# A change to a kernel

A Trainium2 kernel in Tile for eight cores. Each change is traced through the code before it is run; then its result is given, and at the end why.

## The inputs

From the reference program:

~~~python
kernel_name = 'mk_macaron_d1_jaxref_r8_32f7de'
~~~

The reference program's inputs, by name, type and shape, before any split over the cores:

~~~text
L0_attn_x: bfloat16 [8, 512, 128]
L0_attn_q_w: bfloat16 [128, 128]
L0_attn_q_b: bfloat16 [128]
L0_attn_kv_w: bfloat16 [128, 256]
L0_attn_kv_b: bfloat16 [256]
L0_attn_o_w: bfloat16 [128, 128]
L0_attn_o_b: bfloat16 [128]
L0_ffn_ln_gamma: bfloat16 [128]
L0_ffn_ln_beta: bfloat16 [128]
L0_ffn_abel_w: bfloat16 [128, 128]
L0_ffn_abel_b: bfloat16 [128]
L0_ffn_moe_gate_w: bfloat16 [128, 8]
L0_ffn_moe_gate_b: bfloat16 [8]
L0_ffn_ew1: bfloat16 [8, 128, 256]
L0_ffn_eb1: bfloat16 [8, 256]
L0_ffn_ew2: bfloat16 [8, 256, 128]
L0_ffn_eb2: bfloat16 [8, 128]
L0_ffn_gens: bfloat16 [3, 128, 128]
L0_ffn_gc_w: bfloat16 [256, 1]
L0_ffn_gc_b: bfloat16 [1]
~~~

## The kernel

This version passes the check below.

~~~python
import heapq
import math
import ml_dtypes
import numpy as np
from concourse import bass, mybir
F32 = mybir.dt.float32
BF = mybir.dt.bfloat16
HF = mybir.dt.float16
AF = mybir.ActivationFunctionType
ALU = mybir.AluOpType
AX = mybir.AxisListType
P = 128
T = 512
NT = 4
NH = 16
HD = 8
E = 8
EPS = 1e-5
SQ = 4
_S177 = math.sqrt(177.0)
X3 = 2.0 / 3.0
X1 = X3 * (1 + _S177) / 88
X2 = X3 * (1 + _S177) / 352
X4 = (-271 + 29 * _S177) / (315 * X3)
X5 = 11 * (-1 + _S177) / (1260 * X3)
X6 = 11 * (-9 + _S177) / (5040 * X3)
X7 = (89 - _S177) / (5040 * X3 * X3)
Y2 = (857 - 58 * _S177) / 630
def input_shard_spec():
    return {"L0_attn_x": (("core_a", "core_b", "hbm"), None, None)}
class K:
    pass
def _consts():
    k = np.arange(P)
    ca = np.zeros((P, 2 * P), np.float16)
    ca[:, 0:P] = np.eye(P)
    ca[:, P:] = k[:, None] <= k[None, :]
    t = np.arange(T)
    cb = np.zeros((19, 3, 512), np.float32)
    cb[0:3, 0] = np.stack([np.ones(T), (t // 16) * 16, t % 16])
    for i in range(16):
        cb[3 + i, 0] = (t % 256) // 16 == i
    slope = np.arange(1, NH + 1) / NH
    cq = cb[:, 1].reshape(19, NH, 32)
    ck = cb[:, 2].reshape(19, NH, 32)
    cq[0, :, 10] = slope
    cq[0, :, 11] = slope
    cq[1, :, 8] = -1
    cq[2, :, 9] = -1
    ck[0, :, 8] = slope
    ck[0, :, 9] = slope
    ck[1, :, 10] = 1
    ck[2, :, 11] = 1
    for i in range(16):
        cq[3 + i, :, 12 + i] = 1
        ck[3 + i, :, 12:12 + i] = -30000.0
    return ca, cb.reshape(19, 1536).astype(np.float16)
def kernel(tc, ins, outs):
    with tc.sbuf_pool(name="w", bufs=1) as wp, tc.sbuf_pool(name="act", bufs=1) as ap, \
         tc.sbuf_pool(name="rot", bufs=2) as rp, tc.psum_pool(name="ps", bufs=1) as pp:
        _Kernel(tc, ins, outs, wp, ap, rp, pp).build()
class _Kernel:
    def __init__(self, tc, ins, outs, wp, ap, rp, pp):
        self.tc, self.nc, self.out = tc, tc.nc, outs[0]
        self.I = {k[3:]: v for k, v in ins.items()}
        self.wp, self.ap, self.rp, self.pp = wp, ap, rp, pp
        self.ev, self.parked, self.now = {}, {}, 0.0
    def m(self, shape, dt, name):
        return self.pp.tile(shape, dt, name=name, tag="m", bufs=4)
    def s(self, shape, dt, name):
        return self.pp.tile(shape, dt, name=name, tag="s", bufs=2)
    def fire(self, name):
        self.ev[name] = self.now
        for i, g in self.parked.pop(name, []):
            heapq.heappush(self.heap, (self.now, i, g))
    def run(self, stages):
        self.heap = [(t, i, g) for i, (t, g) in enumerate(stages)]
        heapq.heapify(self.heap)
        while self.heap:
            t, i, g = heapq.heappop(self.heap)
            self.now = t
            v = next(g, None)
            if v is None:
                continue
            if isinstance(v, str):
                if v in self.ev:
                    heapq.heappush(self.heap, (max(t, self.ev[v]), i, g))
                else:
                    self.parked.setdefault(v, []).append((i, g))
            else:
                heapq.heappush(self.heap, (t + v, i, g))
        assert not self.parked, list(self.parked)
    def gelu(self, **kw):
        self.nc.scalar.activation(func=AF.Gelu, **kw)
    def exp(self, **kw):
        self.nc.scalar.activation(func=AF.Exp, **kw)
    def loads(self):
        nc, I, wp = self.nc, self.I, self.wp
        row = lambda a: a.rearrange("(o p) -> o p", o=1)
        ca_np, cb_np = _consts()
        wt = lambda shape, name, dt=BF: wp.tile(shape, dt, name=name)
        self.x = x = self.ap.tile([P, 2, 2, P], BF, name="x")
        xr = I["attn_x"][0].rearrange("(h p t) c -> p h t c", h=2, t=2)
        ca = wt([P, 2 * P], "ca", HF)
        self.ew1, self.ew2 = ew1, ew2 = wt([P, E, 2 * P], "ew1"), wt([P, E, 2, P], "ew2")
        self.brow = brow = wt([1, 3 * P + 32], "brow")
        gw, gens = wt([P, E], "gw"), wt([P, 3, P], "gens")
        self.gcab, self.gcb = gcab, gcb = wt([P, P], "gcab"), wt([P, 1], "gcb")
        self.eb2, self.abw = eb2, abw = wt([E, P], "eb2"), wt([P, P], "abw")
        rows, erow = wt([4, P], "rows"), wt([E, P, 2], "erow")
        warm = wp.tile([P, 1], F32, name="warm")
        nc.vector.memset(warm[:], 0.0)
        nc.scalar.activation(out=warm[:], in_=warm[:], func=AF.Gelu)
        self.dum = wt([P, P], "dum")
        nc.vector.memset(self.dum[:], 0.0)
        self.ones = ones = wp.tile([1, P], BF, name="ones")
        nc.vector.memset(ones[:], 1.0)
        self.mhalf = wp.tile([P, NT], F32, name="mhalf")
        nc.vector.memset(self.mhalf[:], -0.5)
        idx = nc.vector.partition_id() % 3
        w1 = lambda a, b: nc.sync.dma_start(out=ew1[:, a:b], in_=I["ffn_ew1"][a:b].rearrange("e p h -> p e h"))
        w2 = lambda a, b: nc.sync.dma_start(out=ew2[:, a:b], in_=I["ffn_ew2"][a:b].rearrange("e (p c) d -> p e c d", c=2))
        nc.sync.dma_start(out=x[:, 0], in_=xr[:, 0])
        nc.sync.dma_start(out=ca[:], in_=nc.inline_tensor(ca_np, "ca_c")[:, :])
        nc.gpsimd.dma_start(out=rows[0:1, :], in_=row(I["ffn_ln_gamma"]))
        nc.gpsimd.dma_start(out=rows[1:2, :], in_=row(I["ffn_ln_beta"]))
        nc.gpsimd.dma_start(out=rows[2:4, :], in_=I["ffn_gc_w"].rearrange("(c p) o -> (c o) p", p=P))
        self.gbb = gbb = wt([P, E], "gbb")
        nc.gpsimd.dma_start(out=gbb[:], in_=row(I["ffn_moe_gate_b"]).broadcast_to([P, E]))
        nc.sync.dma_start(out=gens[:], in_=I["ffn_gens"].rearrange("n p c -> p n c"))
        nc.sync.dma_start(out=erow[:], in_=I["ffn_eb1"].rearrange("e (p c) -> e p c", c=2))
        w1(0, 2)
        nc.sync.dma_start(out=gw[:], in_=I["ffn_moe_gate_w"][:, :])
        nc.sync.dma_start(out=x[:, 1], in_=xr[:, 1])
        w2(0, 2)
        w1(2, 4)
        nc.sync.dma_start(out=eb2[:], in_=I["ffn_eb2"][:, :])
        w2(2, 4)
        w1(4, 8)
        w2(4, 8)
        sd = nc.sync.dma_start
        sd(out=abw[:], in_=I["ffn_abel_w"][:, :])
        sd(out=brow[:, 0:P], in_=row(I["ffn_abel_b"]))
        sd(out=gcab[:], in_=I["ffn_gc_w"][0:P].rearrange("p o -> o p").broadcast_to([P, P]))
        sd(out=gcb[:], in_=row(I["ffn_gc_b"]).broadcast_to([P, 1]))
        self.qw, self.kvw, self.ow = qw, kvw, ow = wt([P, P], "qw"), wt([P, 2 * P], "kvw"), wt([P, P], "ow")
        self.cb, self.qbr = cb, qbr = wt([19, 3, 512], "cb", HF), wt([1, 2, P], "qbr")
        sd(out=qw[:], in_=I["attn_q_w"][:, :])
        sd(out=kvw[:], in_=I["attn_kv_w"][:, :])
        sd(out=cb[:].rearrange("p a b -> p (a b)"), in_=nc.inline_tensor(cb_np, "cb_c")[:, :])
        sd(out=qbr[:, 0, :], in_=row(I["attn_q_b"]))
        sd(out=qbr[:, 1, :], in_=row(I["attn_kv_b"][0:P]))
        sd(out=brow[:, P + 32:2 * P + 32], in_=row(I["attn_kv_b"][P:2 * P]))
        sd(out=ow[:], in_=I["attn_o_w"][:, :])
        sd(out=brow[:, 2 * P + 32:3 * P + 32], in_=row(I["attn_o_b"]))
        self.identb = ca[:, 0:P]
        self.idx, self.gens = idx, gens
        self.ident = wp.tile([P, P], F32, name="ident")
        nc.gpsimd.tensor_copy(out=self.ident[:], in_=self.identb)
        self.cols = wp.tile([P, 20], F32, name="cols")
        self.gw32 = wp.tile([P, E], F32, name="gw32")
        self.tri = wp.tile([P, P], BF, name="tri")
        self.erow, self.rows, self.gw, self.ca = erow, rows, gw, ca
        self.Rb = wp.tile([P, P + 1], HF, name="Rb")
    def cols_stage(self):
        nc = self.nc
        yield 0.0
        ct = self.m([P, 20], F32, "ct")
        for c in range(2):
            nc.tensor.matmul(ct[:, 8 * c:8 * c + 8], lhsT=self.erow[:, :, c], rhs=self.identb[0:E, 0:E], start=True, stop=True)
        nc.tensor.matmul(ct[:, 16:20], lhsT=self.rows[:], rhs=self.identb[0:4, 0:4], start=True, stop=True)
        nc.scalar.copy(out=self.cols[:], in_=ct[:])
        nc.scalar.copy(out=self.gw32[:], in_=self.gw[:])
    def attn_consts(self):
        nc, wp = self.nc, self.wp
        yield 0.0
        nc.gpsimd.tensor_copy(out=self.tri[:], in_=self.ca[:, P:2 * P])
        sc = 1.0 / math.sqrt(HD)
        self.qwp = wp.tile([P, NH, 32], HF, name="qwp")
        self.kwp = wp.tile([P, NH, 32], HF, name="kwp")
        self.vaug = self.ap.tile([P, NT, NH, 16], HF, name="vaug")
        nc.gpsimd.memset(self.qwp[:], 0.0)
        nc.gpsimd.memset(self.kwp[:], 0.0)
        nc.gpsimd.memset(self.vaug[:], 1.0)
        hd = lambda a: a.rearrange("p (h d) -> p h d", d=HD)
        self.crhs = self.cb[:, 0, :]
        self.cq = self.cb[:, 1, :].rearrange("p (h d) -> p h d", d=32)
        self.ck = self.cb[:, 2, :].rearrange("p (h d) -> p h d", d=32)
        nc.gpsimd.tensor_scalar(out=self.qwp[:, :, 0:HD], in0=hd(self.qw[:]), scalar1=sc, scalar2=0.0, op0=ALU.mult, op1=ALU.add)
        nc.gpsimd.tensor_copy(out=self.kwp[:, :, 0:HD], in_=hd(self.kvw[:, 0:P]))
        nc.gpsimd.tensor_scalar(out=self.cq[0:1, :, 0:HD], in0=hd(self.qbr[:, 0, :]), scalar1=sc, scalar2=0.0, op0=ALU.mult, op1=ALU.add)
        nc.gpsimd.tensor_copy(out=self.ck[0:1, :, 0:HD], in_=hd(self.qbr[:, 1, :]))
    def expm(self):
        nc, wp, tc = self.nc, self.wp, self.tc
        yield 0.0
        g = wp.tile([P, 2, P], F32, name="g32")
        nc.vector.tensor_scalar(out=g[:, 0, :], in0=self.gens[:, bass.ds(self.idx, 1), :].rearrange("p o c -> p (o c)"),
                                scalar1=2.0 ** -SQ, scalar2=None, op0=ALU.mult)
        tp = self.m([P, P], F32, "ext")
        nc.tensor.transpose(tp[:], g[:, 0, :], self.ident[:])
        yield 0.3
        nc.scalar.copy(out=g[:, 1, :], in_=tp[:])
        def prod(l, r):
            ps = self.m([P, 2, P], F32, "exps")
            nc.tensor.matmul(ps[:, 0, :], lhsT=l[:, 1, :], rhs=r[:, 0, :], start=True, stop=True)
            nc.tensor.matmul(ps[:, 1, :], lhsT=r[:, 0, :], rhs=l[:, 1, :], start=True, stop=True)
            return ps
        t2 = lambda n: wp.tile([P, 2, P], F32, name=n)
        stt = nc.vector.scalar_tensor_tensor
        rA, tA = t2("ex_rA"), t2("ex_tA")
        u, a2, l, r, t0 = t2("ex_u"), t2("ex_a2"), t2("ex_l"), t2("ex_r"), t2("ex_t")
        yield 0.3
        a2p = prod(g, g)
        yield 0.7
        nc.scalar.copy(out=a2[:], in_=a2p[:])
        stt(out=u[:], in0=a2p[:], scalar=X2 / X1, in1=g[:], op0=ALU.mult, op1=ALU.add)
        i4 = wp.tile([P, P], F32, name="ex_i4")
        nc.gpsimd.tensor_scalar(out=i4[:], in0=self.ident[:], scalar1=X4, scalar2=0.0, op0=ALU.mult, op1=ALU.add)
        nc.gpsimd.tensor_scalar(out=rA[:], in0=g[:], scalar1=X5, scalar2=0.0, op0=ALU.mult, op1=ALU.add)
        for k in range(2):
            nc.gpsimd.tensor_tensor(out=rA[:, k, :], in0=rA[:, k, :], in1=i4[:], op=ALU.add)
        yield 0.5
        a4p = prod(a2, u)
        l0 = t2("ex_l0")
        nc.gpsimd.tensor_scalar(out=l0[:], in0=a2[:], scalar1=X3, scalar2=0.0, op0=ALU.mult, op1=ALU.add)
        stt(out=rA[:], in0=a2[:], scalar=X6, in1=rA[:], op0=ALU.mult, op1=ALU.add)
        yield 0.7
        stt(out=l[:], in0=a4p[:], scalar=X1, in1=l0[:], op0=ALU.mult, op1=ALU.add)
        stt(out=r[:], in0=a4p[:], scalar=X7 * X1, in1=rA[:], op0=ALU.mult, op1=ALU.add)
        for k in range(2):
            nc.gpsimd.tensor_tensor(out=tA[:, k, :], in0=g[:, k, :], in1=self.ident[:], op=ALU.add)
        yield 0.8
        a8p = prod(l, r)
        stt(out=tA[:], in0=a2[:], scalar=Y2, in1=tA[:], op0=ALU.mult, op1=ALU.add)
        yield 0.7
        nc.vector.tensor_tensor(out=t0[:], in0=a8p[:], in1=tA[:], op=ALU.add)
        cur = t0
        for s_ in range(SQ - 1):
            yield 0.4
            ps = prod(cur, cur)
            yield 0.6
            cur = t2("ex_s%d" % s_)
            nc.scalar.copy(out=cur[:, 0, :], in_=ps[:, 0, :])
            nc.vector.tensor_copy(out=cur[:, 1, :], in_=ps[:, 1, :])
        yield 0.4
        ps = prod(cur, cur)
        yield 0.6
        send = wp.tile([P, P], F32, name="ex_send")
        nc.vector.tensor_copy(out=send[:], in_=ps[:, bass.ds((2 - self.idx) // 2, 1), :].rearrange("p o c -> p (o c)"))
        yield 0.3
        allE = wp.tile([P, 8, P], F32, name="allE")
        with tc.collective(replica_groups=[list(range(8))], shared_outs=[allE[:]], sems=1) as cc:
            (recv,) = cc.sems
            cc.remote_dma_broadcast_einops(allE[:], send[:], remote_sem=recv, repeat="R p f -> S p R f")
            cc.wait_inc(recv, 16, acquire=[allE[:]])
        yield 4.4
        vps = self.m([P, P], F32, "vps")
        nc.tensor.matmul(vps[:], lhsT=allE[:, 1, :], rhs=allE[:, 0, :], start=True, stop=True)
        yield 0.5
        v = wp.tile([P, P], F32, name="ex_v")
        nc.vector.tensor_copy(out=v[:], in_=vps[:])
        yield 0.3
        rps = self.m([P, 2, P], F32, "rps")
        nc.tensor.matmul(rps[:, 1, :], lhsT=allE[:, 2, :], rhs=v[:], start=True, stop=True)
        nc.tensor.matmul(rps[:, 0, :], lhsT=v[:], rhs=allE[:, 2, :], start=True, stop=True)
        yield 0.5
        rT = wp.tile([P, P], F32, name="rT")
        nc.vector.tensor_copy(out=rT[:], in_=rps[:, 1, :])
        nc.scalar.copy(out=self.Rb[:, 0:P], in_=rps[:, 0, :])
        yield 0.3
        rg = self.m([P, 1], F32, "rg")
        nc.tensor.matmul(rg[:], lhsT=rT[:], rhs=self.cols[:, 19:20], start=True, stop=True)
        nc.vector.tensor_copy(out=self.Rb[:, P:P + 1], in_=rg[:])
        yield 0.4
        self.fire("R")
    def stats(self, xin):
        nc = self.nc
        mv = self.rp.tile([P, 2, 2], F32, name="mv", bufs=4)
        st = self.rp.tile([P, 2, 6], F32, name="st", bufs=3)
        for t in range(2):
            nc.vector.bn_stats(out=st[:, t, :], in_=xin[:, t, :])
        for t in range(2):
            nc.vector.bn_aggr(out=mv[:, t, :], in_=st[:, t, :])
        return mv
    def rsqrt_affine(self, mv, a, b, name):
        nc = self.nc
        v = self.rp.tile([P, 2], F32, name="v_" + name)
        r = self.rp.tile([P, 2], F32, name="r_" + name)
        nc.vector.tensor_scalar(out=v[:], in0=mv[:, :, 1], scalar1=a, scalar2=b, op0=ALU.mult, op1=ALU.add)
        nc.gpsimd.tensor_tensor(out=r[:], in0=v[:], in1=self.mhalf[:, 0:2], op=ALU.pow)
        return r
    def ffn_tiles(self, nt, n):
        ap = self.ap
        F = K()
        F.nt, F.n = nt, n
        F.xnT = ap.tile([P, nt, P], HF, name="xnT" + n)
        F.xnf = ap.tile([P, nt, P], F32, name="xnf" + n)
        F.w = ap.tile([P, nt, E], F32, name="wgt" + n)
        F.wb = ap.tile([P, nt, E], HF, name="wb" + n)
        F.base = ap.tile([P, nt, P], F32, name="base" + n)
        F.ab = ap.tile([P, nt, P], HF, name="ab" + n)
        F.agl = ap.tile([P, nt], F32, name="agl" + n)
        F.ms = ap.tile([P, nt, P], HF, name="ms" + n)
        F.mv = {}
        return F
    def ffn_norm(self, F, xin, t0, act, ev):
        nc, rp = self.nc, self.rp
        yield 0.0
        F.mv[t0] = mv = self.stats(xin)
        rr = self.rsqrt_affine(mv, 1.0 + EPS, EPS * EPS, "rr")
        yield 1.7
        z = rp.tile([P, 2, P], F32, name="zf")
        zt = self.m([P, 2, P], F32, "zt")
        for t in range(2):
            nc.vector.tensor_scalar(out=z[:, t, :], in0=xin[:, t, :], scalar1=mv[:, t, 0:1], scalar2=rr[:, t:t + 1],
                                    op0=ALU.subtract, op1=ALU.mult)
            nc.tensor.transpose(zt[:, t, :], z[:, t, :], self.ident[:])
        yield 0.9
        g, b = self.cols[:, 16:17], self.cols[:, 17:18]
        xnT, xnf = F.xnT[:, t0:t0 + 2], F.xnf[:, t0:t0 + 2]
        nc.vector.tensor_scalar(out=xnf, in0=zt[:], scalar1=g, scalar2=b, op0=ALU.mult, op1=ALU.add)
        if act:
            nc.scalar.activation(out=xnT, in_=zt[:], func=AF.Identity, scale=g, bias=b)
        else:
            nc.vector.tensor_scalar(out=xnT, in0=zt[:], scalar1=g, scalar2=b, op0=ALU.mult, op1=ALU.add)
        yield 0.5
        self.fire(ev)
    def ffn_base(self, F, xin, t0):
        nc, rp = self.nc, self.rp
        yield 0.0
        mv = F.mv[t0]
        r = self.rsqrt_affine(mv, 1.0, EPS, "r")
        ca = rp.tile([P, 2], F32, name="ca_")
        cb = rp.tile([P, 2], F32, name="cb_")
        nc.gpsimd.tensor_scalar(out=ca[:], in0=r[:], scalar1=0.5, scalar2=1.0, op0=ALU.mult, op1=ALU.add)
        nc.gpsimd.tensor_tensor(out=cb[:], in0=r[:], in1=mv[:, :, 0], op=ALU.mult)
        nc.gpsimd.tensor_scalar(out=cb[:], in0=cb[:], scalar1=-0.5, scalar2=0.0, op0=ALU.mult, op1=ALU.add)
        for t in range(2):
            yield 1.0
            nc.gpsimd.tensor_scalar(out=F.base[:, t0 + t, :], in0=xin[:, t, :], scalar1=ca[:, t:t + 1], scalar2=cb[:, t:t + 1],
                                    op0=ALU.mult, op1=ALU.add)
    def ffn_gate(self, F, evs, done):
        nc, rp, nt = self.nc, self.rp, F.nt
        yield 0.0
        lg = self.m([P, nt, E], F32, "lg")
        for h in range(nt // 2):
            yield evs[h]
            for t in range(2 * h, 2 * h + 2):
                nc.tensor.matmul(lg[:, t, :], lhsT=F.xnf[:, t, :], rhs=self.gw32[:], start=True, stop=True)
        yield 0.4
        l = rp.tile([P, nt, E], F32, name="l%d" % nt)
        nc.vector.tensor_tensor(out=l[:], in0=lg[:], in1=self.gbb[:].unsqueeze(1).to_broadcast([P, nt, E]), op=ALU.add)
        m8 = rp.tile([P, nt, 8], F32, name="m8%d" % nt)
        for t in range(nt):
            nc.vector.max(out=m8[:, t, :], in_=l[:, t, :])
        th = rp.tile([P, nt], F32, name="th%d" % nt)
        w2 = rp.tile([P, nt], F32, name="w2%d" % nt)
        nc.vector.tensor_tensor(out=th[:], in0=m8[:, :, 0], in1=m8[:, :, 1], op=ALU.subtract)
        nc.scalar.activation(out=th[:], in_=th[:], func=AF.Tanh, scale=0.5)
        yield 0.6
        w = F.w
        wa = rp.tile([P, nt, E], F32, name="wa%d" % nt)
        bc = lambda a: a.to_broadcast([P, nt, E])
        tt = nc.vector.tensor_tensor
        tt(out=wa[:], in0=l[:], in1=bc(m8[:, :, 0:1]), op=ALU.is_ge)
        tt(out=w[:], in0=l[:], in1=bc(m8[:, :, 1:2]), op=ALU.is_ge)
        nc.vector.tensor_scalar(out=w2[:], in0=th[:], scalar1=-0.5, scalar2=0.5, op0=ALU.mult, op1=ALU.add)
        tt(out=wa[:], in0=wa[:], in1=bc(th[:].unsqueeze(2)), op=ALU.mult)
        tt(out=w[:], in0=w[:], in1=bc(w2[:].unsqueeze(2)), op=ALU.mult)
        tt(out=w[:], in0=w[:], in1=wa[:], op=ALU.add)
        nc.vector.tensor_copy(out=F.wb[:], in_=w[:])
        yield 0.8
        self.fire(done)
    def ffn_experts(self, F, start, after, gate, done):
        nc, rp, nt = self.nc, self.rp, F.nt
        K_ = 4 // nt
        W = nt * P
        yield start
        if after:
            yield after
        xn = F.xnT[:].rearrange("p t c -> p (t c)")
        hs, ps = [], []
        def hid(u):
            hp = self.s([P, K_, 2, W], F32, "hp")
            h = rp.tile([P, K_, 2, W], HF, name="h", bufs=3)
            for k in range(K_):
                e = K_ * u + k
                for c in range(2):
                    nc.tensor.matmul(hp[:, k, c, :], lhsT=self.ew1[:, e, :].rearrange("p (j c) -> p c j", c=2)[:, c, :], rhs=xn,
                                     start=True, stop=True)
            for k in range(K_):
                e = K_ * u + k
                for c in range(2):
                    self.gelu(out=h[:, k, c, :], in_=hp[:, k, c, :], bias=self.cols[:, 8 * c + e:8 * c + e + 1])
            hs.append(h)
        def proj(u):
            eo = self.m([P, K_, nt, P], F32, "eo")
            for k in range(K_):
                for t in range(nt):
                    for c in range(2):
                        nc.tensor.matmul(eo[:, k, t, :], lhsT=hs[u][:, k, c, t * P:(t + 1) * P], rhs=self.ew2[:, K_ * u + k, c, :],
                                         start=(c == 0), stop=(c == 1))
            p = rp.tile([P, K_, nt, P], HF, name="p", bufs=3)
            wv = F.w[:, :, K_ * u:K_ * u + K_].rearrange("p t e -> p e t").unsqueeze(3).to_broadcast([P, K_, nt, P])
            nc.vector.tensor_tensor(out=p[:], in0=eo[:], in1=wv, op=ALU.mult)
            ps.append(p)
        def fold(u):
            for k in range(K_):
                for t in range(nt):
                    nc.tensor.matmul(mt[:, t, :], lhsT=ps[u][:, k, t, :], rhs=self.identb, start=False,
                                     stop=(u == U - 1 and k == K_ - 1 and t == nt - 1))
        U = E // K_
        dt = 1.2 if nt == 4 else 1.5
        hid(0)
        yield 0.3
        hid(1)
        yield gate
        wt = self.m([E, nt, P], HF, "wt")
        for t in range(nt):
            nc.tensor.transpose(wt[:, t, :], F.wb[:, t, :], self.identb)
        wT = rp.tile([E, nt, P], HF, name="wT%d" % nt)
        nc.vector.tensor_copy(out=wT[:], in_=wt[:])
        mt = self.m([P, nt, P], F32, "mt")
        yield dt - 0.3
        for u in range(U):
            if u + 2 < U:
                hid(u + 2)
            else:
                if u + 2 == U:
                    abp = self.s([P, nt, P], F32, "abp")
                    for t in range(nt):
                        nc.tensor.matmul(abp[:, t, :], lhsT=F.xnT[:, t, :], rhs=self.abw[:], start=True, stop=False)
                        nc.tensor.matmul(abp[:, t, :], lhsT=self.ones[:], rhs=self.brow[:, 0:P], start=False, stop=True)
                    self.gelu(out=F.ab[:], in_=abp[:])
                    tmp = rp.tile([P, nt, P], F32, name="tmp%d" % nt, bufs=1)
                    nc.gpsimd.tensor_tensor(out=tmp[:], in0=F.ab[:], in1=self.gcab[:].unsqueeze(1).to_broadcast([P, nt, P]), op=ALU.mult)
            proj(u)
            if u == 0:
                nc.tensor.matmul(mt[:].rearrange("p t c -> p (t c)"), lhsT=self.eb2[:], rhs=wT[:].rearrange("p t c -> p (t c)"),
                                 start=True, stop=False)
            else:
                fold(u - 1)
            yield dt
        self.fire(done)
        fold(U - 1)
        for h in range(nt // 2):
            nc.vector.tensor_copy(out=F.ms[:, 2 * h:2 * h + 2], in_=mt[:, 2 * h:2 * h + 2])
        nc.vector.tensor_reduce(out=F.agl[:], in_=tmp[:], axis=AX.X, op=ALU.add)
        nc.vector.tensor_scalar(out=F.agl[:], in0=F.agl[:], scalar1=self.gcb[:], scalar2=None, op0=ALU.add)
        yield 0.6
        self.fire("ms" + F.n)
    def ffn_tail(self, F, t0, xout, ev, done):
        nc, rp = self.nc, self.rp
        for e in ev:
            yield e
        mo = self.m([P, 2, P + 1], F32, "mo")
        for t in range(2):
            nc.tensor.matmul(mo[:, t, :], lhsT=F.ms[:, t0 + t, :], rhs=self.Rb[:], start=True, stop=True)
        yield 0.4
        gl = rp.tile([P, 2], F32, name="gl")
        gm = rp.tile([P, 2], F32, name="gm")
        ga = rp.tile([P, 2], F32, name="ga")
        nc.vector.tensor_tensor(out=gl[:], in0=mo[:, :, P], in1=F.agl[:, t0:t0 + 2], op=ALU.add)
        nc.scalar.activation(out=gl[:], in_=gl[:], func=AF.Tanh, scale=0.5)
        yield 0.5
        nc.vector.tensor_scalar(out=ga[:], in0=gl[:], scalar1=-0.25, scalar2=0.25, op0=ALU.mult, op1=ALU.add)
        nc.vector.tensor_scalar(out=gm[:], in0=gl[:], scalar1=0.25, scalar2=0.25, op0=ALU.mult, op1=ALU.add)
        for t in range(2):
            base = F.base[:, t0 + t, :]
            nc.vector.scalar_tensor_tensor(out=base, in0=F.ab[:, t0 + t, :], scalar=ga[:, t:t + 1], in1=base,
                                           op0=ALU.mult, op1=ALU.add)
            nc.vector.scalar_tensor_tensor(out=xout[:, t, :], in0=mo[:, t, 0:P], scalar=gm[:, t:t + 1], in1=base,
                                           op0=ALU.mult, op1=ALU.add)
        yield 1.3
        self.fire(done)
    def attn_pre(self, xin, hf, ev, act):
        nc, rp, ap = self.nc, self.rp, self.ap
        yield ev
        mv = self.stats(xin)
        r = self.rsqrt_affine(mv, 1.0, EPS, "ra")
        yield 1.7
        z = rp.tile([P, 2, P], HF, name="za")
        zt = self.m([P, 2, P], HF, "zta")
        for t in range(2):
            nc.vector.tensor_scalar(out=z[:, t, :], in0=xin[:, t, :], scalar1=mv[:, t, 0:1], scalar2=r[:, t:t + 1],
                                    op0=ALU.subtract, op1=ALU.mult)
            nc.tensor.transpose(zt[:, t, :], z[:, t, :], self.identb)
        xT = rp.tile([P, 2 * P], HF, name="xT")
        nc.vector.tensor_copy(out=xT[:].rearrange("c (p t) -> c t p", t=2), in_=zt[:])
        yield 1.2
        ts = slice(hf * 256, hf * 256 + 256)
        for g in range(4):
            qk = self.m([P, 2, 256], F32, "qk")
            for i, (w_, c_) in enumerate(((self.qwp, self.cq), (self.kwp, self.ck))):
                nc.tensor.matmul(qk[:, i, :], lhsT=c_[:, 4 * g:4 * g + 4, :].rearrange("p a b -> p (a b)"), rhs=self.crhs[:, ts], start=True, stop=False)
                nc.tensor.matmul(qk[:, i, :], lhsT=w_[:, 4 * g:4 * g + 4, :].rearrange("p a b -> p (a b)"), rhs=xT[:], start=False, stop=True)
            qkt = ap.tile([P, 2, 256], HF, name="qkt%d_%d" % (g, hf))
            if g % 2 == 1 and act:
                nc.scalar.copy(out=qkt[:], in_=qk[:])
            else:
                nc.vector.tensor_copy(out=qkt[:], in_=qk[:])
            self.qk[hf].append(qkt)
            if g == 0:
                vp = self.m([P, 2, P], F32, "vp")
                for t in range(2):
                    nc.tensor.matmul(vp[:, t, :], lhsT=xT[:, t * P:(t + 1) * P], rhs=self.kvw[:, P:2 * P], start=True, stop=False)
                    nc.tensor.matmul(vp[:, t, :], lhsT=self.ones[:], rhs=self.brow[:, P + 32:2 * P + 32], start=False, stop=True)
                nc.vector.tensor_copy(out=self.vaug[:, 2 * hf:2 * hf + 2, :, 0:HD], in_=vp[:].rearrange("p t (h d) -> p t h d", d=HD))
            self.fire("qk%d_%d" % (g, hf))
            yield 0.7
    def attn_core(self, hf, after, done):
        nc, rp = self.nc, self.rp
        if after:
            yield after
        yp = self.m([P, NH, 2, 16], F32, "yp")
        chunks = [(hp, kh) for hp in range(NH // 2) for kh in range(hf + 1)]
        loc, mask = {}, []
        def tri():
            d = mask.pop()[:].rearrange("p j (k q) -> p j k q", k=2)[:, :, :, 0:P]
            nc.vector.tensor_tensor(out=d, in0=d, in1=self.tri[:].unsqueeze(1).unsqueeze(1).to_broadcast([P, 2, 2, P]), op=ALU.mult)
        def pv(hp):
            for jj in range(2):
                h = 2 * hp + jj
                for qi in range(2):
                    last = 2 * hf + qi
                    for i in range(last + 1):
                        tl, off = loc[hp, i]
                        o = off + qi * P
                        nc.tensor.matmul(yp[:, h, qi, 0:9], lhsT=tl[:, jj, o:o + P], rhs=self.vaug[:, i, h, 0:9],
                                         start=(i == 0), stop=(i == last))
        for n, (hp, kh) in enumerate(chunks):
            g, j0 = hp // 2, 2 * (hp % 2)
            diag = kh == hf
            K_ = 28 if diag else 12
            w = 384 if diag else 512
            yield "qk%d_%d" % (g, hf)
            sp = self.s([P, 2, T], F32, "sp")
            pt = rp.tile([P, 2, T], BF, name="pt", bufs=8)
            for kk in range(2):
                q0 = P * kk if diag else 0
                for jj in range(2):
                    r = 32 * (j0 + jj)
                    nc.tensor.matmul(sp[:, jj, 256 * kk:256 * kk + 256 - q0], lhsT=self.qk[kh][g][r:r + K_, 1, kk * P:(kk + 1) * P],
                                     rhs=self.qk[hf][g][r:r + K_, 0, q0:256], start=True, stop=True)
                loc[hp, 2 * kh + kk] = (pt, 256 * kk - q0)
            self.exp(out=pt[:, :, 0:w], in_=sp[:, :, 0:w])
            if mask:
                tri()
            if diag:
                mask.append(pt)
            if n >= 2 and chunks[n - 2][0] != chunks[n - 1][0]:
                pv(chunks[n - 2][0])
            yield 0.8 if diag else 1.0
        self.fire(done)
        tri()
        for hp in range(NH // 2 - (2 if hf == 0 else 1), NH // 2):
            pv(hp)
        self.yp[hf] = yp
        yield 0.5
        self.fire("y%d" % hf)
    def attn_post(self, hf, xin, xout, done):
        nc, rp = self.nc, self.rp
        yield "y%d" % hf
        yp = self.yp[hf]
        rs = rp.tile([P, NH, 2], F32, name="rs")
        yield 0.4
        nc.vector.reciprocal(out=rs[:], in_=yp[:, :, :, 8])
        yn = rp.tile([P, 2, NH, HD], HF, name="yn")
        yt = self.m([P, 2, P], HF, "yt")
        for t in range(2):
            nc.vector.tensor_tensor(out=yn[:, t], in0=yp[:, :, t, 0:HD], in1=rs[:, :, t:t + 1].to_broadcast([P, NH, HD]), op=ALU.mult)
            nc.tensor.transpose(yt[:, t, :], yn[:, t].rearrange("p h d -> p (h d)"), self.identb)
        yT = rp.tile([P, 2 * P], HF, name="yT")
        nc.vector.tensor_copy(out=yT[:], in_=yt[:].rearrange("p t c -> p (t c)"))
        op_ = self.m([P, 2, P], F32, "op_")
        yv = yT[:].rearrange("c (p t) -> c t p", t=2)
        for t in range(2):
            nc.tensor.matmul(op_[:, t, :], lhsT=yv[:, t, :], rhs=self.ow[:], start=True, stop=False)
            nc.tensor.matmul(op_[:, t, :], lhsT=self.ones[:], rhs=self.brow[:, 2 * P + 32:3 * P + 32], start=False, stop=True)
        nc.vector.tensor_tensor(out=xout, in0=op_[:], in1=xin, op=ALU.add)
        yield 3.2
        self.fire(done)
    def gather(self, xo, hf, ev):
        nc, tc = self.nc, self.tc
        yield ev
        yield 0.0
        every = self.ap.tile([P, 8, 2 * P], BF, name="every%d" % hf)
        with tc.collective(replica_groups=[list(range(8))], shared_outs=[every[:]], sems=1) as cc:
            (recv,) = cc.sems
            cc.remote_dma_broadcast_einops(every[:], xo[:].rearrange("p t c -> p (t c)"), remote_sem=recv, repeat="R p f -> S p R f")
            cc.wait_inc(recv, 16, acquire=[every[:]])
        o = self.out[:, hf * 256:hf * 256 + 256, :].rearrange("r (p t) c -> p r (t c)", t=2)
        for q in range(2):
            nc.sync.dma_start(out=o[:, 4 * q:4 * q + 4], in_=every[:, 4 * q:4 * q + 4])
    def build(self):
        with self.tc.manual_schedule():
            self.plan()
    def chain(self, *gens):
        for g in gens:
            yield from g
    def when(self, ev, g):
        yield ev
        yield from g
    def dummy(self, n):
        yield 0.0
        d = self.m([P, P], F32, "dump")
        for _ in range(n):
            self.nc.tensor.matmul(d[:], lhsT=self.dum[:], rhs=self.dum[:], start=True, stop=True)
    def plan(self):
        ap = self.ap
        self.qk, self.yp = [[], []], {}
        self.loads()
        x0 = self.x
        x1 = [ap.tile([P, 2, P], F32, name="x1_%d" % h) for h in range(2)]
        x2 = [ap.tile([P, 2, P], F32, name="x2_%d" % h) for h in range(2)]
        xo = [ap.tile([P, 2, P], BF, name="xo_%d" % h) for h in range(2)]
        F, GA, GB = self.ffn_tiles(4, "F"), self.ffn_tiles(2, "A"), self.ffn_tiles(2, "B")
        G = (GA, GB)
        st = [(3.6, self.cols_stage()), (3.35, self.expm())]
        st += [(2.9 + 0.4 * h, self.ffn_norm(F, x0[:, h], 2 * h, True, "nF%d" % h)) for h in range(2)]
        st += [(7.5 + 2.5 * h, self.ffn_base(F, x0[:, h], 2 * h)) for h in range(2)]
        st += [(4.0, self.ffn_gate(F, ["nF0", "nF1"], "gF")), (13.0, self.attn_consts()),
               (5.0, self.ffn_experts(F, "nF1", None, "gF", "eF"))]
        for h in range(2):
            st += [(0.0, self.ffn_tail(F, 2 * h, x1[h], ["R", "msF"] if h == 0 else ["x1_0"], "x1_%d" % h)),
                   (0.0, self.attn_pre(x1[h], h, "x1_%d" % h, h == 0)),
                   (0.0, self.attn_core(h, None if h == 0 else "c0", "c%d" % h)),
                   (0.0, self.attn_post(h, x1[h][:], x2[h][:], "x2_%d" % h)),
                   (0.0, self.when("x2_%d" % h, self.ffn_norm(G[h], x2[h], 0, False, "nG%d" % h))),
                   (0.0, self.when("nG%d" % h, self.ffn_base(G[h], x2[h], 0))),
                   (0.0, self.when("x2_%d" % h, self.ffn_gate(G[h], ["nG%d" % h], "gG%d" % h))),
                   (0.0, self.ffn_experts(G[h], "nG%d" % h, "c1" if h == 0 else "eG0", "gG%d" % h, "eG%d" % h)),
                   (0.0, self.ffn_tail(G[h], 0, xo[h], ["ms" + "AB"[h]], "xo%d" % h)),
                   (0.0, self.gather(xo[h], h, "xo%d" % h))]
        st += [(0.2 + 0.3 * i, self.dummy(3)) for i in range(10)] + [(3.4 + 0.5 * i, self.dummy(2)) for i in range(10)]
        self.run(st)
~~~

## The check

Each version is built for the chip and then run in the instruction-level simulator with its race detector on. The run must end, and the outputs must be finite and agree with the reference within bounds. A version can fail by a data race, a semaphore race, a deadlock, NaN or inf, wrong values, a read of memory that it has not written, or a refusal by the build. The simulator fills memory that was never written with NaN and refuses most reads of bytes that still belong to an earlier tile. Tile gives a tile its slot at its first write; tiles of one tag take their slots in the order in which the code first writes them, while other ready work may be reordered; a deadlock over slots is found when the kernel is built.

## Change 1, to the kernel above

~~~diff
--- before.py
+++ after.py
@@ -121,17 +121,17 @@
         w1 = lambda a, b: nc.sync.dma_start(out=ew1[:, a:b], in_=I["ffn_ew1"][a:b].rearrange("e p h -> p e h"))
         w2 = lambda a, b: nc.sync.dma_start(out=ew2[:, a:b], in_=I["ffn_ew2"][a:b].rearrange("e (p c) d -> p e c d", c=2))
         nc.sync.dma_start(out=x[:, 0], in_=xr[:, 0])
+        nc.sync.dma_start(out=gens[:], in_=I["ffn_gens"].rearrange("n p c -> p n c"))
+        nc.sync.dma_start(out=x[:, 1], in_=xr[:, 1])
         nc.sync.dma_start(out=ca[:], in_=nc.inline_tensor(ca_np, "ca_c")[:, :])
         nc.gpsimd.dma_start(out=rows[0:1, :], in_=row(I["ffn_ln_gamma"]))
         nc.gpsimd.dma_start(out=rows[1:2, :], in_=row(I["ffn_ln_beta"]))
         nc.gpsimd.dma_start(out=rows[2:4, :], in_=I["ffn_gc_w"].rearrange("(c p) o -> (c o) p", p=P))
         self.gbb = gbb = wt([P, E], "gbb")
         nc.gpsimd.dma_start(out=gbb[:], in_=row(I["ffn_moe_gate_b"]).broadcast_to([P, E]))
-        nc.sync.dma_start(out=gens[:], in_=I["ffn_gens"].rearrange("n p c -> p n c"))
         nc.sync.dma_start(out=erow[:], in_=I["ffn_eb1"].rearrange("e (p c) -> e p c", c=2))
         w1(0, 2)
         nc.sync.dma_start(out=gw[:], in_=I["ffn_moe_gate_w"][:, :])
-        nc.sync.dma_start(out=x[:, 1], in_=xr[:, 1])
         w2(0, 2)
         w1(2, 4)
         nc.sync.dma_start(out=eb2[:], in_=I["ffn_eb2"][:, :])
@@ -308,7 +308,7 @@
         yield 0.0
         F.mv[t0] = mv = self.stats(xin)
         rr = self.rsqrt_affine(mv, 1.0 + EPS, EPS * EPS, "rr")
-        yield 1.7
+        yield 1.6
         z = rp.tile([P, 2, P], F32, name="zf")
         zt = self.m([P, 2, P], F32, "zt")
         for t in range(2):
@@ -616,8 +616,8 @@
         xo = [ap.tile([P, 2, P], BF, name="xo_%d" % h) for h in range(2)]
         F, GA, GB = self.ffn_tiles(4, "F"), self.ffn_tiles(2, "A"), self.ffn_tiles(2, "B")
         G = (GA, GB)
-        st = [(3.6, self.cols_stage()), (3.35, self.expm())]
-        st += [(2.9 + 0.4 * h, self.ffn_norm(F, x0[:, h], 2 * h, True, "nF%d" % h)) for h in range(2)]
+        st = [(4.7, self.cols_stage()), (3.2, self.expm())]
+        st += [(2.4 + 0.85 * h, self.ffn_norm(F, x0[:, h], 2 * h, True, "nF%d" % h)) for h in range(2)]
         st += [(7.5 + 2.5 * h, self.ffn_base(F, x0[:, h], 2 * h)) for h in range(2)]
         st += [(4.0, self.ffn_gate(F, ["nF0", "nF1"], "gF")), (13.0, self.attn_consts()),
                (5.0, self.ffn_experts(F, "nF1", None, "gF", "eF"))]
@@ -632,5 +632,5 @@
                    (0.0, self.ffn_experts(G[h], "nG%d" % h, "c1" if h == 0 else "eG0", "gG%d" % h, "eG%d" % h)),
                    (0.0, self.ffn_tail(G[h], 0, xo[h], ["ms" + "AB"[h]], "xo%d" % h)),
                    (0.0, self.gather(xo[h], h, "xo%d" % h))]
-        st += [(0.2 + 0.3 * i, self.dummy(3)) for i in range(10)] + [(3.4 + 0.5 * i, self.dummy(2)) for i in range(10)]
+        st += [(0.2, self.dummy(32))] + [(3.5 + 0.5 * i, self.dummy(4)) for i in range(10)]
         self.run(st)
~~~

### Trace

1. The diff, in order.
- `loads`: the `gens` and `x[:, 1]` loads move up on the sync queue, ahead of `ca`. Tiles and sources are unchanged.
- `ffn_norm`: the first delay goes from 1.7 to 1.6, for all three users of that stage.
- `plan`: `cols_stage` 3.6 to 4.7, `expm` 3.35 to 3.2, F norms from 2.9/3.3 to 2.4/3.25.
- Dummies: ten of 3 matmuls become one of 32 at 0.2. The later ten start at 3.5 with 4 matmuls each. They use PSUM tag "m" (4 slots).

2. Moved loads. `gens` comes from `gw, gens = wt([P, E], "gw"), wt([P, 3, P], "gens")`, and `xr` and `x` stand at the top of `loads`. Both moved lines follow those names. No stage is emitted before `self.loads()` returns, so every reader of `x` or `gens` follows its DMA in program order. The Trainium skill's DMA page says queue order is not completion order; here Tile's semaphore on each written tile orders the reader, so the queue swap decides nothing.

3. Does any read of `cols` or `gw32` precede its write, now that `cols_stage` is later? It yields 0.0, then at 4.7 writes `ct`, `cols`, `gw32`. Norm 0 starts at 2.4, resumes at 4.0 for `z` and the transposes, then at 4.9 reads `self.cols[:, 16:17]`. 4.9 is after 4.7. Norm 1 runs 3.25, 4.85, 5.75, and reads at 5.75. The gate starts at 4.0 but yields "nF0" before its first matmul; nF0 fires at 5.4, so `gw32` is read then. Experts park on "nF1" until 6.25, before any Gelu bias read. `expm` reads `cols[:, 19:20]` at about 17.5. The narrowest margin is 0.2, and it is in the right direction.

4. Other names. `F.mv[t0]` is set at 2.4 and 3.25; `ffn_base` reads at 7.5 and 10.0. `expm` at 3.2 reads `self.ident` and `self.idx`, both set in `loads`. `dum` is memset there, before the dummy at 0.2.

5. Slots of "m", in emission order. At 0.2 one dump is written 32 times and has no reader. 3.2: `ext`, read at 3.5. 3.8: a2p, last read 4.5. 4.0: zt0, live to 4.9, plus a dump. 4.7: `ct`, read at once by two-operand copies on ScalarE. 4.85: zt1, live to 5.75. 5.0: a4p to 5.7, plus a dump. 5.4: `lg`, live to 6.65. At 5.5 the dump joins zt1, a4p and `lg`: four tiles, four slots. 6.5: a8p, dump and `lg`, three.

6. Could strict rotation lock? zt1 would take zt0's slot, so PE waits for norm 0's reads at 4.9. Those need `cols`, produced by `ct` at 4.7, ahead on PE; the VectorE work between is z for norm 1, needing no PE result. The dump at 5.5 would take zt1's slot; its readers at 5.75 follow only the stts on a4p, already issued on PE. The dump at 6.5 would take `lg`'s; its reader at 6.65 needs matmuls of 5.4 and 6.25. No cycle forms under either policy.

7. Later stretch. nF1 was 3.3+1.7+0.9+0.5=6.4, now 6.25; `expm` also moves by 0.15. Experts and `expm` keep their spacing: gF at 8.05, first u at 8.95, middle u=4 at 13.75, last u=7 at 17.35. `mt`, `eo` and one `expm` tile make three. `vps` at 15.9 and `rps` at 16.7 to 17.2 fit likewise. `attn_consts` at 13.0 uses GpSimd only and no "m" tile.

8. Norms A and B share the 1.6 delay; `cols` is long written, and `x2` comes through events. Each zt there goes to readers already covered by slots above; the 0.1 shift changes interleaving with `attn_core`, whose scores use tag "s".

9. The 32 matmuls: bf16 SBUF operands, `[P, P]` fp32 output of 512 bytes in one bank, each start=True. They are same-engine writes in issue order, as the PSUM page states for TensorE, and nothing reads them.

10. Weighing. The riskiest new access is norm 0's read of `cols` at 4.9, closed by `st = [(4.7, self.cols_stage()), ...`. The tightest slot point is 5.5, with exactly four. No fault was found; the forecast is a pass.

Verdict before the run: it passes the check (chance of passing: 94 in 100).

### Result

The version passed the check.

## Why change 1 passed

A near version read memory that it had not written, or went out of bounds:

~~~text
concourse.bass_interp.WorkerFailure: Worker process crashed during simulation: 1 (exit code 1), 2 (exit code 1), 3 (exit code 1), 4 (exit code 1), 5 (exit code 1), 6 (exit code 1), 7 (exit code 1), 8 (exit code 1)
Worker 1 raised RuntimeError: Attempt to read data for sbuf tensor cols_169 (id: 30) accessed memory that's uninitialized
(The other workers' errors are in this exception's `raised`, and on stderr.)
~~~

From that version to this one:

~~~diff
--- before.py
+++ after.py
@@ -617,5 +617,5 @@
         F, GA, GB = self.ffn_tiles(4, "F"), self.ffn_tiles(2, "A"), self.ffn_tiles(2, "B")
         G = (GA, GB)
-        st = [(5.0, self.cols_stage()), (3.2, self.expm())]
+        st = [(4.7, self.cols_stage()), (3.2, self.expm())]
         st += [(2.4 + 0.85 * h, self.ffn_norm(F, x0[:, h], 2 * h, True, "nF%d" % h)) for h in range(2)]
         st += [(7.5 + 2.5 * h, self.ffn_base(F, x0[:, h], 2 * h)) for h in range(2)]
~~~

The riskiest place is norm 0's read of `cols`. `ffn_norm` starts at 2.4, makes `zt` at 2.4+1.6=4.0, and at 4.0+0.9=4.9 takes `g, b = self.cols[:, 16:17], self.cols[:, 17:18]`. The stages are sorted by time in `run`, so the code that writes `cols` must be popped before 4.9. `st = [(4.7, self.cols_stage()), (3.2, self.expm())]` does that with 0.2 to spare: `nc.scalar.copy(out=self.cols[:], in_=ct[:])` is emitted first, and Tile then makes the reader wait for it.

The near version had `(5.0, self.cols_stage())`. Norm 0 was then emitted at 4.9, before any write of `cols`; with no earlier writer, there is nothing to wait for. Its message, that sbuf tensor `cols_169` "accessed memory that's uninitialized", fits this; the reading stage is `ffn_norm` for half 0, since every other reader of `cols` is emitted after 5.0 (norm 1 reads only at 5.75).

The deciding rule comes from the code and the check's text: a reader depends only on writes that the code has already emitted, and a version can fail by a read of memory that it has not written. The moved loads are harmless, because `loads` emits them all before any stage runs.

On a chip. No chip run of this version is shown, and a pass in the simulator leaves that open.

The trace in hindsight. The forecast was right. Step 3 decided it, comparing 4.7 with 4.9; recounted, norm 0 gives 2.4, 4.0, 4.9, 5.4 and norm 1 gives 3.25, 4.85, 5.75, 6.25.

One small error is in step 5: `ct` "read at once by two-operand copies on ScalarE". Only `nc.scalar.copy(out=self.cols[:], in_=ct[:])` reads `ct`; the other copy reads `self.gw`. Nothing rests on it. Step 8 also claims too much: the slots "above" in steps 5 to 7 are counted only for the F stretch, so they do not cover the `zt` tiles of norms A and B, and the step leaves out that `attn_core` also holds `yp` on tag "m"; the pass, not that step, shows that no slot deadlock arose there.

The slot counts of steps 5 to 7 recount correctly, four at 5.5 included. The run settles the doubt of step 6 about a slot deadlock under the builder's policy.

To carry over. When a change retimes stages that a time-ordered scheduler emits, add up the delays of the writing stage and of each reading stage, and check that the first write of each shared tile is emitted before its first read.
